# A change to a kernel

A Trainium2 kernel in raw Bass. Each change is traced through the code before it is run; then its result is given, and at the end why.

## The inputs

From the reference program:

~~~python
kernel_name = 'mk_gnn_preln_d2_gnn_r8_50e8cd'
~~~

The reference program's inputs, by name, type and shape:

~~~text
x: float32 [12500, 128]
src: int32 [212500]
dst: int32 [212500]
edge_attr_128: float32 [212500, 128]
L0_gnn_Wq: float32 [128, 128]
L0_gnn_bq: float32 [128]
L0_gnn_Wk: float32 [128, 128]
L0_gnn_bk: float32 [128]
L0_gnn_Wv: float32 [128, 128]
L0_gnn_bv: float32 [128]
L0_gnn_Ws: float32 [128, 128]
L0_gnn_bs: float32 [128]
L0_gnn_Wg: float32 [384, 1]
L0_gnn_bg: float32 [1]
L0_gnn_gamma: float32 [128]
L0_gnn_beta: float32 [128]
L0_gnn_alpha: float32 []
L1_gnn_W_src: float32 [128, 128]
L1_gnn_W_dst: float32 [128, 128]
L1_gnn_W_edge: float32 [128, 128]
L1_gnn_attn_src: float32 [4, 32]
L1_gnn_attn_dst: float32 [4, 32]
L1_gnn_attn_edge: float32 [4, 32]
~~~

## The kernel

This version passes the check below. Parts that the changes do not touch are left out, as marked.

~~~python
from contextlib import ExitStack
import numpy as np
import concourse.bass as bass
from concourse import mybir
from concourse.alu_op_type import AluOpType as ALU
ACT = mybir.ActivationFunctionType
AX = mybir.AxisListType.X
F32 = mybir.dt.float32
I32 = mybir.dt.int32
BF16 = mybir.dt.bfloat16
P = 128
D = 128
H = 4
HD = D // H
GT = 4
NS = 4
CT = P // H
EPS = 1e-5
# ... lines 19 to 25 stand in the diff
def build(nc, A, n_nodes, n_edges):
    NT, ET = sizes(n_nodes, n_edges)
    NP = NT * P
    EP = ET * P
    G = ET // GT
    C = ET // CT
    ST = ET // P
    SL = ST * P
    assert G % 4 == 0 and G >= 12 and ET * H == C * P and C % GT == 0 and NP + NT <= 2 * ET * H and 7 * SL <= NP
    def dram(name, shape, dt=F32):
        return nc.dram_tensor(name, shape, dt, kind="Internal").ap()
    qv_table = dram("qv_table", (NP, 2 * D))
    ks_table = dram("ks_table", (NP, 2 * D))
    hs_table = dram("hs_table", (NP, D + H))
    ed_table = dram("ed_table", (NP, 3 * H), BF16)
    gathered = dram("gathered", (G, P, GT * D))
    rows_out = [dram(f"rows_out{n}", (ET * H, P)) for n in range(2)]
    rows_in = [dram(f"rows_in{n}", (ET * H, P)) for n in range(2)]
    with ExitStack() as ctx:
        def sb(name, shape, dt=F32):
            return ctx.enter_context(nc.sbuf_tensor(name, shape, dt))
        phase_sems = []
        def sem(name):
            phase_sems.append(nc.alloc_semaphore(name=name))
            return phase_sems[-1]
        def phase(program, *args):
            program(*args)
            nc.clear_and_free_semaphores(phase_sems)
            nc.all_engine_barrier()
            phase_sems.clear()
        def sems(name, n):
            return [sem(f"{name}{i}") for i in range(n)]
        X = sb("X", [P, NT, D])
        SUM = sb("SUM", [P, NP])
        W = sb("W", [P, 2 * ET * H])
        W1, W2 = W[:, 0:ET * H], W[:, ET * H:2 * ET * H]
        REL = sb("REL", [P, ET])
        z_agg = W[:, NP:NP + NT]
        SRC = sb("SRC", [P, ET], I32)
# ... lines 65 to 71 stand in the diff
                self.at = 0
            def __call__(self, n):
                self.at += n
                assert self.at <= SCR.shape[1], self.at
                return SCR[:, self.at - n:self.at]
        def chained(eng, s):
            count = [0]
            def link(ins):
                count[0] += 1
                ins.then_inc(s, 1)
                eng.wait_ge(s, count[0])
            return link
        def wait(eng, s, value):
            if not isinstance(value, int) or value > 0:
                eng.wait_ge(s, value)
        def done(eng, s, i, k, each=1, less=0):
            n = len(s)
            wait(eng, s[k % n], (i * (4 // n) + k // n + 1) * each - less)
        def loop(eng, n, body):
            body(0)
            if n > 1:
                with eng.Fori(1, n) as i:
                    body(i)
        def loop_ahead(eng, n, body):
            body(0, False)
            if n > 2:
# ... lines 98 to 105 stand in the diff
            return t[:, bass.ds(start, n)]
        def setup():
            s_load, s_const, s_iota, s_first = sem("set_load"), sem("set_const"), sem("set_iota"), sem("set_first")
# ... lines 109 to 115 stand in the diff
                    sp.dma_start(SRC[:, :], A["src_tiles"]).then_inc(s_load, 16)
                    sp.dma_start(dst_i, A["dst_tiles"]).then_inc(s_load, 16)
                    sp.dma_start(first_i, A["tile_first"].partition_broadcast(P)).then_inc(s_load, 16)
                    for c in range(2):
                        ts = slice(c * NT // 2, (c + 1) * NT // 2)
                        sp.dma_start(X[:, ts, :], A["x"].rearrange("(t p) d -> p t d", p=P)[:, ts, :]).then_inc(s_load, 16)
                    sp.wait_ge(s_load, 5 * 16)
# ... lines 123 to 129 stand in the diff
                @block.vector
                def _(dve):
                    link = chained(dve, s_chain)
                    dve.wait_ge(s_iota, 1)
                    link(nc.vector.tensor_copy(iota_row[:, :], iota_i))
                    dve.wait_ge(s_const, 2)
                    link(nc.vector.tensor_copy(ident_b[:, :], ident[:, :]))
                    dve.wait_ge(s_load, 5 * 16)
                    link(nc.vector.tensor_tensor(REL[:, :], dst_i, first_i, ALU.subtract))
        def moments(link, st, mean, dev, var, s_var):
            link(nc.vector.tensor_tensor(mean, st[:, :, 1], st[:, :, 4], ALU.add))
            link(nc.vector.tensor_scalar(mean, mean, 0.5, None, ALU.mult))
            link(nc.vector.tensor_tensor(dev, st[:, :, 1], st[:, :, 4], ALU.subtract))
            link(nc.vector.tensor_scalar(dev, dev, 0.5, None, ALU.mult))
            link(nc.vector.tensor_tensor(dev, dev, dev, ALU.mult))
            link(nc.vector.tensor_tensor(var, st[:, :, 2], st[:, :, 5], ALU.add))
            link(nc.vector.tensor_scalar(var, var, 1.0 / D, EPS, ALU.mult, ALU.add))
            nc.vector.tensor_tensor(var, var, dev, ALU.add).then_inc(s_var, 1)
        def norm_stats(name, stats, scale_out, shift_out, tmp):
            s_stats, s_chain, s_var, s_std = (sem(f"{name}_{x}") for x in ("stats", "chain", "var", "std"))
            st = stats.rearrange("p (t k) -> p t k", k=6)
            with nc.Block() as block:
                @block.vector
                def _(dve):
                    link = chained(dve, s_chain)
                    def step_dve(i):
                        for k in range(NS):
                            t = bass.ds(i * NS + k, 1)
# ... lines 158 to 171 left out
        def node_tables(layer):
            name = f"t{layer}"
            width = 4 * D if layer == 0 else 2 * D
            carve = Carve()
            stats, tmp = carve(6 * NT), carve(3 * NT)
            scale, shift = carve(NT), carve(NT)
            weights, extra = carve(width), carve(width)
            h, hT = ([carve(D) for _ in range(NS)] for _ in range(2))
# ... lines 180 to 182 left out
            s_w = sem(f"{name}_weights")
            s_h, s_T, s_hT, s_mm, s_out, s_stored, s_free = (
                sems(f"{name}_{x}", NS) for x in ("h", "T", "hT", "mm", "out", "stored", "free"))
            s_prod = sem(f"{name}_prod")
# ... lines 187 to 190 left out
            else:
# ... lines 192 to 196 left out
                s_split, s_parts = sem(f"{name}_split"), sem(f"{name}_parts")
            each = 16 * (2 if layer == 0 else 1)
            with nc.Block() as block:
                @block.sync
                def _(sp):
                    for to, of in loads:
                        sp.dma_start(to, of).then_inc(s_w, 16)
                    def step_sp(i):
                        for s in range(NS):
                            wait(sp, s_out[s], i + 1)
# ... lines 207 to 216 left out
                def _(act):
                    def normalise(t, s):
                        nc.scalar.activation(h[s], X[:, bass.ds(t, 1), :].rearrange("p a d -> p (a d)"),
                                             ACT.Relu, bias=cols(shift, t, 1), scale=cols(scale, t, 1)).then_inc(s_h[s], 1)
                    for s in range(NS):
                        normalise(s, s)
                    def step_act(i, last):
                        for s in range(NS):
                            wait(act, s_T[s], i + 1)
                            wait(act, s_mm[s], i)
                            nc.scalar.copy(hT[s], psum[s][:, 0:D]).then_inc(s_hT[s], 1)
# ... lines 228 to 231 left out
                def _(pe):
                    pe.wait_ge(s_w, len(loads) * 16)
                    for s in range(NS):
                        pe.wait_ge(s_h[s], 1)
                        nc.tensor.transpose(psum[s][:, 0:D], h[s], ident[:, :]).then_inc(s_T[s], 1)
                    def step_pe(i, last):
                        for s in range(NS):
                            wait(pe, s_hT[s], i + 1)
                            if not last:
                                wait(pe, s_h[s], i + 2)
                                nc.tensor.transpose(psum[s][:, 0:D], h[s], ident[:, :]).then_inc(s_T[s], 1)
                            wait(pe, s_free[s], i)
                            nc.tensor.matmul(psum[NS + s][:, 0:width], hT[s], weights, start=True, stop=True).then_inc(s_mm[s], 1)
                    loop_ahead(pe, NT // NS, step_pe)
                @block.vector
                def _(dve):
                    dve.wait_ge(s_w, len(loads) * 16)
                    def step_dve(i):
                        for s in range(NS):
                            bank, o = psum[NS + s], out[s]
                            wait(dve, s_mm[s], i + 1)
                            wait(dve, s_stored[s], i * each)
                            if layer == 0:
                                nc.vector.tensor_tensor(o, bank[:, :], extra, ALU.add).then_inc(s_out[s], 1)
                                wait(dve, s_out[s], i + 1)
                                dve.sem_inc(s_free[s], 1)
                            else:
                                at = X[:, bass.ds(i * NS + s, 1), :].rearrange("p a d -> p (a d)")
                                nc.vector.tensor_copy(o[:, 0:D], bank[:, 0:D])
                                nc.vector.tensor_tensor(at, at, bank[:, D:2 * D], ALU.add)
                                wait(dve, s_out[s - 1], i + (s > 0))
                                nc.vector.tensor_tensor(prod, bank[:, 0:2 * D], extra, ALU.mult).then_inc(s_free[s], 1)
                                wait(dve, s_free[s], i + 1)
                                by_head = prod.rearrange("p (a d) -> p a d", d=HD)
                                nc.vector.tensor_reduce(cols(e_dst, (i * NS + s) * H, H), by_head[:, H:2 * H, :], AX, ALU.add)
                                nc.vector.tensor_reduce(o[:, D:D + H], by_head[:, 0:H, :], AX, ALU.add).then_inc(s_out[s], 1)
                    loop(dve, NT // NS, step_dve)
                    if layer == 1:
                        dve.wait_ge(s_out[NS - 1], NT // NS)
                        left = e_dst.rearrange("p (t h) -> p t h", h=H)
                        for q in range(3):
                            nc.vector.tensor_copy(parts[:, :, q, :], left).then_inc(s_split, 1)
                            if q < 2:
                                dve.wait_ge(s_split, 2 * q + 1)
                                nc.vector.tensor_tensor(left, left, parts[:, :, q, :], ALU.subtract).then_inc(s_split, 1)
                                dve.wait_ge(s_split, 2 * q + 2)
        def pass_a(layer):
# ... lines 279 to 285 left out
            carve = Carve()
            got = [carve(GT * row) for _ in range(4)]
            def carve_hot(n):
                return carve(n) if layer == 0 else carve(n // 2).bitcast(BF16)
            window = [carve_hot(GT * win) for _ in range(4)]
            onehot, onehotT = ([carve_hot(GT * P) for _ in range(2)] for _ in range(2))
            turned = [psum[s][:, :] if layer == 0 else psum[s][:, 0:GT * P // 2].bitcast(BF16) for s in range(2)]
            work = [carve(GT * D if layer == 0 else 3 * GT * H) for _ in range(2)]
            index = [carve(GT).bitcast(I32) for _ in range(4)]
            xe = [carve(GT * P) for _ in range(4)] if layer == 1 else None
            if layer == 1:
                w_edge, blockdiag, w4 = carve(D), carve(H), carve(H)
            turn = carve(2)[0:1, :]
            first = SUM[0:1, 0:ET].bitcast(I32)
            s_first, s_prep, s_w4, s_zero, s_turn = (sem(f"{name}_{x}") for x in ("first", "prep", "w4", "zero", "turn"))
            s_index, s_got, s_kept, s_used = (sems(f"{name}_{x}", 4) for x in ("index", "got", "kept", "used"))
            s_win, s_side = (sems(f"{name}_{x}", 4) for x in ("window", "side"))
            s_hot, s_T, s_hotT, s_log = (sems(f"{name}_{x}", 2) for x in ("onehot", "T", "onehotT", "logits"))
            if layer == 1:
                s_xe, s_part = sems(f"{name}_xedge", 4), sems(f"{name}_part", 2)
            with nc.Block() as block:
                @block.sync
                def _(sp):
                    sp.dma_start(first, A["tile_first"]).then_inc(s_first, 16)
                    if layer == 1:
                        sp.dma_start(SRC[:, :], A["src_tiles"]).then_inc(s_first, 16)
                    if layer == 1:
                        sp.dma_start(w_edge, A["W_edge"]).then_inc(s_prep, 16)
                        sp.wait_ge(s_zero, 1)
                        for h in range(H):
                            sp.dma_start(blockdiag[h * HD:(h + 1) * HD, h:h + 1],
# ... lines 317 to 323 stand in the diff
                            for j in range(GT):
                                sp.dma_start(window[k][:, j * win:(j + 1) * win], wtable[bass.ds(starts[k * GT + j], P), :]).then_inc(s_win[k], 16)
                            if layer == 1:
                                sp.dma_start(xe[k], A["xe_T"][:, bass.ds(g * GT * P, GT * P)]).then_inc(s_xe[k], 16)
                    loop(sp, G // 4, step_sp)
                @block.scalar
                def _(act):
                    def stage_index(i, k):
                        nc.scalar.copy(index[k % 4], cols(SRC, (i * 4 + k) * GT, GT)).then_inc(s_index[k % 4], 1)
                    act.wait_ge(s_first, 16 * (1 + layer))
                    for k in range(4):
                        stage_index(0, k)
                    def step_act(i, last):
                        for k in range(4):
                            done(act, s_T, i, k)
                            done(act, s_side, i, k - 2)
                            nc.scalar.copy(onehotT[k % 2], turned[k % 2]).then_inc(s_hotT[k % 2], 1)
                            done(act, s_got, i, k, 16 * GT)
                            kept = got[k].rearrange("p (t d) -> p t d", t=GT)[:, :, feat:feat + D]
                            to = gathered[bass.ds(i * 4 + k, 1), :, :].rearrange("a p (t d) -> (a p) t d", t=GT)
                            act.dma_start(to, kept).then_inc(s_kept[k], 16)
                            if not last:
# ... lines 346 to 350 left out
                def _(pool):
                    nc.gpsimd.memset(turn[:, 0:1], 0.0).then_inc(s_turn, 1)
                    pool.wait_ge(s_turn, 1)
                    def step_pool(i):
                        for k in range(4):
                            wait(pool, s_turn, i * 4 + k + 1)
                            done(pool, s_index, i, k)
                            done(pool, s_used, i, k - 4)
                            done(pool, s_kept, i, k - 4, 16)
                            nc.gpsimd.tensor_tensor(turn[:, 1:2], turn[:, 0:1], turn[:, 0:1], ALU.add).then_inc(s_turn, 1)
                            for j in range(GT):
                                pool.indirect_dma_start(out=got[k][:, j * row:(j + 1) * row], out_offset=None, in_=table,
                                                        in_offset=bass.IndirectOffsetOnAxis(ap=index[k][:, j:j + 1], axis=0)).then_inc(s_got[k], 16)
                    loop(pool, G // 4, step_pool)
                @block.tensor
                def _(pe):
                    if layer == 1:
                        pe.wait_ge(s_prep, 5 * 16)
                        nc.tensor.matmul(psum[4][:, 0:H], w_edge, blockdiag, start=True, stop=True).then_inc(s_w4, 1)
                        pe.wait_ge(s_w4, 2)
                    def transposes(i, k):
                        done(pe, s_hot, i, k)
                        done(pe, s_hotT, i, k - 2)
                        for j in range(GT):
                            last = nc.tensor.transpose(turned[k % 2][:, j * P:(j + 1) * P], onehot[k % 2][:, j * P:(j + 1) * P], eye[:, :])
                        last.then_inc(s_T[k % 2], 1)
                    def side(i, k):
                        done(pe, s_hotT, i, k)
                        done(pe, s_win, i, k, 16 * GT)
                        done(pe, s_used, i, k - 2)
                        bank, s = psum[2 + k % 2], k % 2
                        if layer == 1:
                            done(pe, s_xe, i, k, 16)
                        for j in range(GT):
                            hot = onehotT[s][:, j * P:(j + 1) * P]
                            if layer == 0:
                                last = nc.tensor.matmul(bank[:, j * D:(j + 1) * D], hot, window[k][:, j * D:(j + 1) * D], start=True, stop=True)
                            else:
                                nc.tensor.matmul(bank[:, j * win:(j + 1) * win], hot, window[k][:, j * win:(j + 1) * win], start=True, stop=True)
                                last = nc.tensor.matmul(bank[:, GT * win + j * H:GT * win + (j + 1) * H], xe[k][:, j * P:(j + 1) * P], w4, start=True, stop=True)
                        last.then_inc(s_side[k], 1)
                    transposes(0, 0)
                    def step_pe(i, last):
                        for k in range(4):
                            if not (last and k == 3):
                                transposes(i, k + 1)
                            side(i, k)
                    loop_ahead(pe, G // 4, step_pe)
                @block.vector
                def _(dve):
                    if layer == 1:
                        nc.vector.memset(blockdiag, 0.0).then_inc(s_zero, 1)
                        dve.wait_ge(s_w4, 1)
                        nc.vector.tensor_copy(w4, psum[4][:, 0:H]).then_inc(s_w4, 1)
                    def one_hots(i, k):
# ... lines 406 to 412 stand in the diff
                        done(dve, s_log, i, k - 2)
                        rows = got[k].rearrange("p (t d) -> p t d", t=GT)
                        at, bank, w = (i * 4 + k) * GT * H, psum[2 + k % 2], work[k % 2]
                        if layer == 0:
                            nc.vector.tensor_tensor(w.rearrange("p (t d) -> p t d", t=GT), rows[:, :, 0:D],
                                                    bank[:, :].rearrange("p (t d) -> p t d", t=GT), ALU.mult).then_inc(s_used[k], 1)
                            done(dve, s_used, i, k)
                            nc.vector.tensor_reduce(cols(W1, at, GT * H), w.rearrange("p (a d) -> p a d", d=HD), AX, ALU.add).then_inc(s_log[k % 2], 1)
                        else:
                            w1, w2, e_dst = (w[:, n * GT * H:(n + 1) * GT * H] for n in range(3))
                            nc.vector.tensor_reduce(e_dst.rearrange("p (t h) -> p t h", t=GT),
                                                    bank[:, 0:GT * win].rearrange("p (t q h) -> p t h q", t=GT, q=3), AX, ALU.add).then_inc(s_part[k % 2], 1)
                            done(dve, s_part, i, k)
                            nc.vector.tensor_tensor(w2, e_dst, bank[:, GT * win:GT * (win + H)], ALU.add)
                            nc.vector.tensor_tensor(w1.rearrange("p (t h) -> p t h", t=GT), rows[:, :, D:D + H],
                                                    e_dst.rearrange("p (t h) -> p t h", t=GT), ALU.add).then_inc(s_used[k], 1)
                            done(dve, s_used, i, k)
                            nc.vector.scalar_tensor_tensor(cols(W1, at, GT * H), w1, SLOPE, w1, ALU.mult, ALU.max)
                            nc.vector.scalar_tensor_tensor(cols(W2, at, GT * H), w2, SLOPE, w2, ALU.mult, ALU.max).then_inc(s_log[k % 2], 1)
                    one_hots(0, 0)
                    def step_dve(i, last):
                        for k in range(4):
                            if not (last and k == 3):
# ... lines 436 to 438 left out
        def transpose_all(name, src, dst):
            half = GT // 2 * P
            stage = [SCR[:, SCR.shape[1] - (n + 1) * half:SCR.shape[1] - n * half] for n in range(2)]
            s_stage, s_T, s_copied = (sems(f"{name}_{x}", 2) for x in ("stage", "T", "copied"))
            with nc.Block() as block:
                @block.scalar
                def _(act):
                    def step_act(i):
                        for n in range(2):
                            wait(act, s_T[n], i)
                            nc.scalar.copy(stage[n], cols(src, (i * 2 + n) * half, half)).then_inc(s_stage[n], 1)
                    loop(act, C // GT, step_act)
                @block.tensor
                def _(pe):
                    def step_pe(i):
                        for n in range(2):
                            wait(pe, s_stage[n], i + 1)
                            wait(pe, s_copied[n], i)
                            for j in range(GT // 2):
                                last = nc.tensor.transpose(psum[n][:, j * P:(j + 1) * P], stage[n][:, j * P:(j + 1) * P], ident[:, :])
                            last.then_inc(s_T[n], 1)
                    loop(pe, C // GT, step_pe)
                @block.vector
                def _(dve):
                    def step_dve(i):
                        for n in range(2):
                            wait(dve, s_T[n], i + 1)
                            nc.vector.tensor_copy(cols(dst, (i * 2 + n) * half, half), psum[n][:, 0:half]).then_inc(s_copied[n], 1)
                    loop(dve, C // GT, step_dve)
        def edge_softmax(name, logits, scale):
            carve = Carve()
# ... lines 470 to 483 left out
            s_rows, s_idx, s_stored, s_chain, s_flags, s_Tflags, s_sub, s_exp, s_less, s_inv, s_weights, s_top = (
                sem(f"{name}_{x}") for x in ("rows", "idx", "stored", "chain", "flags", "Tflags", "sub", "exp", "less",
                                             "inv", "weights", "top"))
            s_heads, s_back = sems(f"{name}_heads", len(logits)), sem(f"{name}_back")
            s_ends, s_Tends, s_strips, s_Tstrips = (sems(f"{name}_{x}", 2) for x in ("ends", "Tends", "strips", "Tstrips"))
# ... lines 489 to 494 left out
            with nc.Block() as block:
# ... lines 496 to 581 left out
                def _(act):
                    for n in range(N):
                        act.wait_ge(s_sub, n + 1)
                        nc.scalar.activation(head[n], head[n], ACT.Exp, scale=scale).then_inc(s_exp, 1)
                @block.gpsimd
                def _(pool):
                    def less_top(n):
                        pool.wait_ge(s_top, n + 1)
                        nc.gpsimd.tensor_tensor(head[n], head[n], slots[n % 2 * 2], ALU.subtract).then_inc(s_sub, 1)
                    less_top(0)
                    for n in range(N):
                        bwd = slots[n % 2 * 2 + 1]
                        pool.wait_ge(s_Tends[TOTAL], n + 1)
                        nc.gpsimd.tensor_tensor(bwd, bwd, head[n], ALU.subtract).then_inc(s_less, 1)
# ... lines 596 to 600 left out
                def _(pe):
# ... lines 602 to 604 left out
                    def ends(kind, n):
                        pe.wait_ge(s_ends[kind], n + 1)
                        turn_ends(psum[2 * kind], slots[n % 2 * 2][:, SL - 1:SL], slots[n % 2 * 2 + 1][:, 0:1], s_Tends[kind])
                    def strips(kind, n):
                        pe.wait_ge(s_strips[kind], n + 1)
                        bank = psum[2 * kind + 1]
                        nc.tensor.transpose(bank[:, 0:1], strip_f[kind][0:1, 0:P], ident[0:1, 0:1])
                        nc.tensor.transpose(bank[:, 1:2], strip_b[kind][0:1, 1:P + 1], ident[0:1, 0:1]).then_inc(s_Tstrips[kind], 1)
                    pe.wait_ge(s_flags, 1)
                    turn_ends(psum[4], flags[:, 0:1], flags[:, 1:2], s_Tflags)
                    ends(MAX, 0)
                    strips(MAX, 0)
                    for n in range(N):
                        ends(TOTAL, n)
                        if n + 1 < N:
                            ends(MAX, n + 1)
                        strips(TOTAL, n)
                        if n + 1 < N:
                            strips(MAX, n + 1)
            for n, W in reversed(list(enumerate(logits))):
                transpose_all(f"{name}_in{n}", place[n], W)
        def pass_b(layer):
# ... lines 627 to 643 stand in the diff
            s_read = s_sum if layer == 0 else s_total
            full = msg if layer == 0 else total
# ... lines 646 to 652 stand in the diff
                        for k in range(4):
                            g = i * 4 + k
                            done(sp, s_msg, i, k - 4)
                            sp.dma_start(kept[k], gathered[bass.ds(g, 1), :, :].rearrange("a p n -> (a p) n")).then_inc(s_kept[k], 16)
                            if layer == 1:
                                done(sp, s_he, i, k - 4)
                                sp.dma_start(xe[k], A["xe_T"][:, bass.ds(g * GT * P, GT * P)]).then_inc(s_xe[k], 16)
                    loop(sp, G // 4, step_sp)
                by_head = lambda t: t.rearrange("p (a d) -> p a d", d=HD)
                def weights_of(t, i, k):
                    return cols(t, (i * 4 + k) * GT * H, GT * H).unsqueeze(2).broadcast_to([P, GT * H, HD])
                @block.scalar
# ... lines 665 to 674 stand in the diff
                            if not (last and k == 3):
# ... lines 676 to 682 stand in the diff
                    def step_pool(i):
                        for k in range(4):
                            done(pool, s_kept, i, k, 16)
                            done(pool, s_read, i, k - 2, 1 + layer)
                            nc.gpsimd.tensor_tensor(by_head(msg[k % 2]), by_head(kept[k]), weights_of(W1, i, k), ALU.mult).then_inc(s_msg[k], 1)
                    loop(pool, G // 4, step_pool)
                @block.tensor
                def _(pe):
                    def edges(i, k):
                        done(pe, s_xe, i, k, 16)
                        done(pe, s_me, i, k - 2, 2)
                        for j in range(GT):
                            last = nc.tensor.matmul(psum[4 + k % 2][:, j * D:(j + 1) * D], xe[k % 4][:, j * P:(j + 1) * P], w_edge_T, start=True, stop=True)
                        last.then_inc(s_he[k % 4], 1)
                    if layer == 1:
                        pe.wait_ge(s_first, 32)
                    if layer == 1:
                        edges(0, 0)
                        edges(0, 1)
                    def step_pe(i, last_turn):
                        for k in range(4):
                            if layer == 1 and not (last_turn and k >= 2):
# ... lines 705 to 714 stand in the diff
                def _(dve):
# ... lines 716 to 721 stand in the diff
                        if n == 0:
                            done(dve, s_he, i, k)
                            done(dve, s_sum, i, k - 2)
                        at = ((i * 4 + k) * 2 + n) * GT * H // 2
                        weights = cols(W2, at, GT * H // 2).unsqueeze(2).broadcast_to([P, GT * H // 2, HD])
                        nc.vector.tensor_tensor(halves(total[k % 2], n), halves(psum[4 + k % 2], n), weights, ALU.mult).then_inc(s_me[k % 2], 1)
                    def all_messages(i, k, n):
                        if n == 0:
                            done(dve, s_msg, i, k)
# ... lines 731 to 755 stand in the diff
            wg2, wg3, wg_agg = carve(1), carve(1), carve(1)
            s_wg, s_diff = sem(f"{name}_wg"), sem(f"{name}_diff")
            s_stage, s_T, s_copied = (sems(f"{name}_{x}", NS) for x in ("stage", "T", "copied"))
            with nc.Block() as block:
                if not onto_x:
                    @block.sync
                    def _(sp):
                        for n, to in ((1, wg2), (2, wg3)):
                            sp.dma_start(to, A["Wg"][n * D:(n + 1) * D, :]).then_inc(s_wg, 16)
                        sp.wait_ge(s_wg, 2 * 16)
                @block.scalar
                def _(act):
                    def step_act(i):
                        for s in range(NS):
                            wait(act, s_T[s], i)
                            nc.scalar.copy(stage[s], cols(SUM, (i * NS + s) * P, P)).then_inc(s_stage[s], 1)
                    loop(act, NT // NS, step_act)
                @block.tensor
                def _(pe):
                    if not onto_x:
                        pe.wait_ge(s_diff, 1)
                    def step_pe(i):
                        for s in range(NS):
                            wait(pe, s_stage[s], i + 1)
                            wait(pe, s_copied[s], i)
                            if not onto_x:
                                nc.tensor.matmul(psum[s][:, P:P + 1], stage[s], wg_agg, start=True, stop=True)
                            nc.tensor.transpose(psum[s][:, 0:P], stage[s], ident[:, :]).then_inc(s_T[s], 1)
                    loop(pe, NT // NS, step_pe)
                @block.vector
                def _(dve):
                    if not onto_x:
                        dve.wait_ge(s_wg, 2 * 16)
                        nc.vector.tensor_tensor(wg_agg, wg2, wg3, ALU.subtract).then_inc(s_diff, 1)
                    def step_dve(i):
                        for s in range(NS):
                            wait(dve, s_T[s], i + 1)
                            if onto_x:
                                x = X[:, bass.ds(i * NS + s, 1), :].rearrange("p a d -> p (a d)")
                                nc.vector.tensor_tensor(x, x, psum[s][:, 0:P], ALU.add).then_inc(s_copied[s], 1)
                            else:
                                nc.vector.tensor_copy(cols(z_agg, i * NS + s, 1), psum[s][:, P:P + 1])
                                nc.vector.tensor_copy(cols(SUM, (i * NS + s) * P, P), psum[s][:, 0:P]).then_inc(s_copied[s], 1)
                    loop(dve, NT // NS, step_dve)
        def gate_and_norm():
            n = max(n for n in range(1, NT) if NT % n == 0 and 2 * n * D <= SCR.shape[1] * 2 // 3)
            CH = NT // n
            U = max(u for u in range(1, 6) if n % u == 0)
            carve = Carve()
            tmp = [carve(n * D) for _ in range(2)]
            wg, gamma, beta = carve(3 * D), carve(D), carve(D)
            z, dev, var, mean, scale, shift = (carve(NT) for _ in range(6))
# ... lines 808 to 810 left out
            s_load, s_chain, s_wg, s_prod, s_dot, s_diff, s_z, s_e, s_var, s_std, s_affine, s_norm, s_scaled, s_rst, s_x = (
                sem(f"g_{x}") for x in ("load", "chain", "wg", "prod", "dot", "diff", "z", "e", "var", "std",
                                        "affine", "norm", "scaled", "rst", "x"))
            s_stats = sem("g_stats")
# ... lines 815 to 819 left out
            with nc.Block() as block:
                @block.sync
                def _(sp):
                    for to, of in ((wg, A["Wg"].rearrange("n a -> (n a)")), (gamma, A["gamma"]), (beta, A["beta"]), (alpha, A["alpha"]), (neg_bg, A["bg"])):
                        sp.dma_start(to, of.partition_broadcast(P)).then_inc(s_load, 16)
# ... lines 825 to 827 left out
                def _(pool):
                    pt = nc.gpsimd.tensor_tensor
                    wg_skip = wg[:, 0:D]
                    def front(c):
# ... lines 832 to 835 left out
                        pt(skip[:, columns(c)], skip[:, columns(c)], SUM[:, columns(c)], ALU.subtract).then_inc(s_diff, 1)
                    def scaled(c):
                        rows = t3(SUM[:, columns(c)])
                        pool.wait_ge(s_norm, (c + 1) * n)
                        pt(rows, rows, over(gamma), ALU.mult).then_inc(s_scaled, 1)
                    def onto_x(c):
                        rows = SUM[:, columns(c)]
                        pool.wait_ge(s_rst, c + 1)
                        x = X[:, tiles(c), :].rearrange("p t d -> p (t d)")
                        pt(x, x, rows, ALU.add).then_inc(s_x, 1)
# ... lines 846 to 854 left out
                def _(act):
                    def gate(c):
                        act.wait_ge(s_z, c + 1)
                        nc.scalar.activation(z[:, tiles(c)], z[:, tiles(c)], ACT.Exp, scale=-1.0).then_inc(s_e, 1)
                    gate(0)
                    for c in range(CH):
# ... lines 861 to 863 left out
                        with act.Fori(c * n // U, (c + 1) * n // U) as i:
                            for j in range(U):
                                t = i * U + j
                                rows = cols(SUM, t * D, D)
                                nc.scalar.activation(rows, rows, ACT.Identity, bias=cols(shift, t, 1), scale=cols(scale, t, 1)).then_inc(s_norm, 1)
# ... lines 869 to 871 left out
                def _(dve):
                    link, v = chained(dve, s_chain), nc.vector
                    dve.wait_ge(s_load, 6 * 16)
                    v.tensor_tensor(wg[:, 0:D], wg[:, 0:D], wg[:, 2 * D:3 * D], ALU.add).then_inc(s_wg, 1)
                    def dots(c):
                        ts = tiles(c)
                        dve.wait_ge(s_prod, c + 1)
                        v.tensor_reduce(z[:, ts], t3(tmp[c % 2]), AX, ALU.add).then_inc(s_dot, 1)
                        dve.wait_ge(s_dot, c + 1)
                        v.scalar_tensor_tensor(z[:, ts], z[:, ts], neg_bg, z_agg[:, ts], ALU.add, ALU.add).then_inc(s_z, 1)
                    def front(c):
                        ts, rows, diff = tiles(c), SUM[:, columns(c)], skip[:, columns(c)]
# ... lines 884 to 889 left out
                        with dve.Fori(c * n // U, (c + 1) * n // U) as i:
                            for j in range(U):
                                v.bn_stats(cols(stats, (i * U + j) * 6, 6), cols(SUM, (i * U + j) * D, D)).then_inc(s_stats, 1)
# ... lines 893 to 897 left out
                        v.scalar_tensor_tensor(shift[:, ts], mean[:, ts], -1.0, scale[:, ts], ALU.mult, ALU.mult).then_inc(s_affine, 1)
                    def back(c):
                        rows, low = SUM[:, columns(c)], skip[:, columns(c)]
# ... lines 901 to 903 left out
                        v.scalar_tensor_tensor(rows, rows, 0.0, low, ALU.max, ALU.add).then_inc(s_rst, 1)
# ... lines 905 to 912 left out
        def store():
            s_stored = sem("o_stored")
            whole, rest = n_nodes // P, n_nodes % P
            with nc.Block() as block:
                @block.sync
                def _(sp):
                    sp.dma_start(A["out"][0:whole * P, :].rearrange("(t p) d -> p t d", p=P), X[:, 0:whole, :]).then_inc(s_stored, 16)
                    if rest:
                        sp.dma_start(A["out"][whole * P:n_nodes, :], X[0:rest, whole, :]).then_inc(s_stored, 16)
# ... lines 922 to 935 left out
def kernel(x, src, dst, edge_attr_128, L0_gnn_Wq, L0_gnn_bq, L0_gnn_Wk, L0_gnn_bk, L0_gnn_Wv, L0_gnn_bv,
# ... lines 937 to 940 left out
    n_nodes, n_edges = x.shape[0], src.shape[0]
    NT, ET = sizes(n_nodes, n_edges)
# ... lines 943 to 957 left out
        "tile_first": dst_pad.reshape(ET, P)[:, 0].reshape(1, ET),
# ... lines 959 to 966 left out
    ins, A = {}, {}
    for name, a in arrays.items():
        a = np.ascontiguousarray(a)
        ins[f"in_{name}"] = a
        A[name] = nc.dram_tensor(f"in_{name}", a.shape, mybir.dt.from_np(a.dtype), kind="ExternalInput").ap()
    A["out"] = nc.dram_tensor("out", (n_nodes, D), F32, kind="ExternalOutput").ap()
# ... lines 973 to 975 left out
~~~

## The check

Each version is built for the chip and then run in the instruction-level simulator with its race detector on. The run must end, and the outputs must be finite and agree with the reference within bounds. A version can fail by a data race, a semaphore race, a deadlock, NaN or inf, wrong values, a read of memory that it has not written, or a refusal by the build. The simulator fills memory that was never written with NaN and refuses most reads of bytes that still belong to an earlier tile.

## Change 1, to the kernel above

~~~diff
--- before.py
+++ after.py
@@ -19,7 +19,7 @@
 SLOPE = 0.2
 BIG = 1e30
 def sizes(n_nodes, n_edges):
-    node_tiles = -(-(n_nodes + P + 1) // P)
+    node_tiles = -(-(n_nodes + 2 * P) // P)
     node_tiles += -node_tiles % NS
     unit = P * P
     return node_tiles, -(-n_edges // unit) * P
@@ -65,7 +65,7 @@
         SCR = sb("SCR", [P, 9472])
         ident = sb("ident", [P, P])
         ident_b = sb("ident_b", [P, P], BF16)
-        iota_row = sb("iota_row", [P, P])
+        iota_row = sb("iota_row", [P, 2 * P])
         psum = [ctx.enter_context(nc.psum_tensor(f"bank{i}", [P, 512], F32)) for i in range(8)]
         class Carve:
             def __init__(self):
@@ -98,8 +98,8 @@
                 with eng.Fori(1, n - 1) as i:
                     body(i, False)
             body(n - 1, True)
-        def window_starts(eng, engine, first, i):
-            return nc.values_load_multi_w_load_instructions(first[0:1, bass.ds(i * 4 * GT, 4 * GT)], engines=[engine],
+        def window_starts(engine, first, at, n):
+            return nc.values_load_multi_w_load_instructions(first[0:1, bass.ds(at, n)], engines=[engine],
                                                             min_val=0, max_val=n_nodes,
                                                             skip_runtime_bounds_check_because="every dst is a node, or the padding's row")[1]
         def cols(t, start, n):
@@ -109,7 +109,7 @@
             s_chain = sem("set_chain")
             dst_i = SUM[:, 0:ET].bitcast(I32)
             first_i = SUM[:, ET:2 * ET].bitcast(I32)
-            iota_i = SUM[:, 2 * ET:2 * ET + P].bitcast(I32)
+            iota_i = SUM[:, 2 * ET:2 * ET + 2 * P].bitcast(I32)
             with nc.Block() as block:
                 @block.sync
                 def _(sp):
@@ -123,7 +123,7 @@
                 @block.gpsimd
                 def _(pool):
                     pool.memset(ident[:, :], 0.0).then_inc(s_const, 1)
-                    pool.iota(iota_i, pattern=[[1, P]], base=0, channel_multiplier=0).then_inc(s_iota, 1)
+                    pool.iota(iota_i, pattern=[[1, 2 * P]], base=0, channel_multiplier=0).then_inc(s_iota, 1)
                     pool.wait_ge(s_const, 1)
                     pool.affine_select(out=ident[:, :], in_=ident[:, :], compare_op=ALU.not_equal, fill=1.0,
                                        base=0, pattern=[[-1, P]], channel_multiplier=1).then_inc(s_const, 1)
@@ -317,7 +317,7 @@
                                          A["attn_edge"][h:h + 1, :].rearrange("a d -> d a")).then_inc(s_prep, 16)
                     sp.wait_ge(s_first, 16 * (1 + layer))
                     def step_sp(i):
-                        starts = window_starts(sp, mybir.EngineType.SP, first, i)
+                        starts = window_starts(mybir.EngineType.SP, first, i * 4 * GT, 4 * GT)
                         for k in range(4):
                             g = i * 4 + k
                             done(sp, s_side, i, k - 4)
@@ -406,7 +406,7 @@
                         done(dve, s_T, i, k - 2)
                         rel = cols(REL, (i * 4 + k) * GT, GT).unsqueeze(2).broadcast_to([P, GT, P])
                         nc.vector.tensor_tensor(onehot[k % 2].rearrange("p (t n) -> p t n", t=GT), rel,
-                                                iota_row[:, :].unsqueeze(1).broadcast_to([P, GT, P]), ALU.is_equal).then_inc(s_hot[k % 2], 1)
+                                                iota_row[:, 0:P].unsqueeze(1).broadcast_to([P, GT, P]), ALU.is_equal).then_inc(s_hot[k % 2], 1)
                     def logits(i, k):
                         done(dve, s_side, i, k)
                         done(dve, s_got, i, k, 16 * GT)
@@ -627,17 +627,25 @@
             name = f"b{layer}"
             carve = Carve()
             kept = [carve(GT * D) for _ in range(4)]
-            onehot, msg = ([carve(GT * P) for _ in range(2)] for _ in range(2))
-            apart = [carve(GT * P) for _ in range(2)]
+            PAIRS = GT // 2
+            msg = [carve(GT * P) for _ in range(2)]
+            onehot = [carve(3 * PAIRS * P) for _ in range(2)]
+            narrow = lambda t, q: t[:, q * P:(q + 1) * P]
+            wide = lambda t, q: t[:, (PAIRS + 2 * q) * P:(PAIRS + 2 * q + 2) * P]
+            hot_width = (1 if layer == 0 else 3) * PAIRS * P
+            apart = [carve(hot_width) for _ in range(2)]
             if layer == 1:
                 xe, total = ([carve(GT * P) for _ in range(n)] for n in (4, 2))
                 w_edge_T = carve(D)
-            first = SRC[0:1, :]
+            first = SRC[0:1, :].rearrange("p (a two) -> p a two", two=2)[:, :, 0]
+            of_pairs = lambda t: t[:, :].rearrange("p (a two) -> p a two", two=2)
+            firsts, shift = of_pairs(SRC), SCR[:, SCR.shape[1] - ET // 2:]
             s_first = sem(f"{name}_first")
             s_kept = sems(f"{name}_kept", 4)
             s_msg = sems(f"{name}_msg", 4)
             s_hot, s_sum, s_apart = (sems(f"{name}_{x}", 2) for x in ("onehot", "sum", "apart"))
-            s_add, s_zero = (sem(f"{name}_{x}") for x in ("add", "zero"))
+            s_wide = sems(f"{name}_wide", 2) if layer == 0 else None
+            s_add, s_zero, s_rel = (sem(f"{name}_{x}") for x in ("add", "zero", "rel"))
             if layer == 1:
                 s_xe, s_he = (sems(f"{name}_{x}", 4) for x in ("xedge", "hedge"))
                 s_me, s_total = (sems(f"{name}_{x}", 2) for x in ("msgedge", "total"))
@@ -646,7 +654,7 @@
             with nc.Block() as block:
                 @block.sync
                 def _(sp):
-                    sp.dma_start(first, A["tile_first"]).then_inc(s_first, 16)
+                    sp.dma_start(SRC[:, :], A["tile_first"].partition_broadcast(P)).then_inc(s_first, 16)
                     if layer == 1:
                         sp.dma_start(w_edge_T, A["W_edge_T"]).then_inc(s_first, 16)
                     def step_sp(i):
@@ -665,10 +673,13 @@
                 def _(act):
                     def distances(i, k):
                         done(act, s_hot, i, k - 2)
-                        for j in range(GT):
-                            last = nc.scalar.activation(apart[k % 2][:, j * P:(j + 1) * P], iota_row[:, :], ACT.Abs, scale=-1.0,
-                                                        bias=cols(REL, (i * 4 + k) * GT + j, 1))
+                        for q in range(PAIRS):
+                            for j, part, n in ((0, narrow, P), (1, wide, 2 * P)):
+                                if j == 0 or layer == 1:
+                                    last = nc.scalar.activation(part(apart[k % 2], q), iota_row[:, 0:n], ACT.Abs, scale=-1.0,
+                                                                bias=cols(REL, (i * 4 + k) * GT + 2 * q + j, 1))
                         last.then_inc(s_apart[k % 2], 1)
+                    act.wait_ge(s_rel, 1)
                     distances(0, 0)
                     def step_act(i, last):
                         for k in range(4):
@@ -676,7 +687,7 @@
                                 distances(i, k + 1)
                             done(act, s_apart, i, k)
                             done(act, s_sum, i, k - 2)
-                            nc.scalar.activation(onehot[k % 2], apart[k % 2], ACT.Relu, scale=-1.0, bias=1.0).then_inc(s_hot[k % 2], 1)
+                            nc.scalar.activation(onehot[k % 2][:, 0:hot_width], apart[k % 2], ACT.Relu, scale=-1.0, bias=1.0).then_inc(s_hot[k % 2], 1)
                     loop_ahead(act, G // 4, step_act)
                 @block.gpsimd
                 def _(pool):
@@ -705,10 +716,13 @@
                                 edges(i, k + 2)
                             done(pe, s_hot, i, k)
                             done(pe, s_msg, i, k) if layer == 0 else done(pe, s_total, i, k, 2)
-                            wait(pe, s_add, (i * 4 + k - 1) * GT)
-                            for j in range(GT):
-                                last = nc.tensor.matmul(psum[k % 2][:, j * P:(j + 1) * P], full[k % 2][:, j * D:(j + 1) * D],
-                                                        onehot[k % 2][:, j * P:(j + 1) * P], start=True, stop=True)
+                            if layer == 0:
+                                done(pe, s_wide, i, k)
+                            wait(pe, s_add, (i * 4 + k - 1) * PAIRS)
+                            for q in range(PAIRS):
+                                window, rows = psum[k % 2][:, 2 * q * P:2 * (q + 1) * P], full[k % 2]
+                                nc.tensor.matmul(window, rows[:, (2 * q + 1) * D:(2 * q + 2) * D], wide(onehot[k % 2], q), start=True, stop=False)
+                                last = nc.tensor.matmul(window[:, 0:P], rows[:, 2 * q * D:(2 * q + 1) * D], narrow(onehot[k % 2], q), start=False, stop=True)
                             last.then_inc(s_sum[k % 2], 1)
                     loop_ahead(pe, G // 4, step_pe)
                 @block.vector
@@ -716,6 +730,11 @@
                     nc.vector.memset(SUM[:, :], 0.0).then_inc(s_zero, 1)
                     dve.wait_ge(s_zero, 1)
                     dve.wait_ge(s_first, 32 if layer == 1 else 16)
+                    nc.vector.tensor_tensor(shift, firsts[:, :, 1], firsts[:, :, 0], ALU.subtract).then_inc(s_zero, 1)
+                    dve.wait_ge(s_zero, 2)
+                    second = of_pairs(REL)[:, :, 1]
+                    nc.vector.tensor_tensor(second, second, shift, ALU.add).then_inc(s_rel, 1)
+                    dve.wait_ge(s_rel, 1)
                     def halves(t, n):
                         return by_head(t[:, n * GT * D // 2:(n + 1) * GT * D // 2])
                     def edge_messages(i, k, n):
@@ -731,25 +750,31 @@
                         done(dve, s_me, i, k, 2, 1 - n)
                         t = halves(total[k % 2], n)
                         nc.vector.tensor_tensor(t, t, halves(msg[k % 2], n), ALU.add).then_inc(s_total[k % 2], 1)
-                    def add(i, k, j, starts):
-                        t = (i * 4 + k) * GT + j
-                        wait(dve, s_add, t)
-                        w = SUM[:, bass.ds(starts[k * GT + j], P)]
-                        nc.vector.tensor_tensor(w, w, psum[k % 2][:, j * P:(j + 1) * P], ALU.add).then_inc(s_add, 1)
-                    between = [(edge_messages, 0), (edge_messages, 1), (all_messages, 0), (all_messages, 1)]
-                    if layer == 1:
-                        for k in range(2):
-                            for step, n in between:
-                                step(0, k, n)
+                    def wide_one_hots(i, k, n):
+                        done(dve, s_sum, i, k - 2)
+                        rel = cols(REL, (i * 4 + k) * GT, GT).rearrange("p (a two) -> p a two", two=2)[:, :, 1:2].broadcast_to([P, PAIRS, 2 * P])
+                        nc.vector.tensor_tensor(onehot[k % 2][:, PAIRS * P:].rearrange("p (a n) -> p a n", n=2 * P), rel,
+                                                iota_row[:, :].unsqueeze(1).broadcast_to([P, PAIRS, 2 * P]), ALU.is_equal).then_inc(s_wide[k % 2], 1)
+                    def add(i, k, q, starts):
+                        wait(dve, s_add, (i * 4 + k) * PAIRS + q)
+                        w = SUM[:, bass.ds(starts[k * PAIRS + q], 2 * P)]
+                        nc.vector.tensor_tensor(w, w, psum[k % 2][:, 2 * q * P:2 * (q + 1) * P], ALU.add).then_inc(s_add, 1)
+                    between = [[(wide_one_hots, 0)], []] if layer == 0 else [[(edge_messages, 0), (edge_messages, 1)], [(all_messages, 0), (all_messages, 1)]]
+                    for k in range(2):
+                        for step, n in between[0] + between[1]:
+                            step(0, k, n)
                     def step_dve(i, last):
-                        starts = window_starts(dve, mybir.EngineType.DVE, first, i)
+                        starts = window_starts(mybir.EngineType.DVE, first, i * 4 * PAIRS, 4 * PAIRS)
                         for k in range(4):
                             done(dve, s_sum, i, k)
-                            for j, (step, n) in enumerate(between):
-                                add(i, k, j, starts)
-                                if layer == 1 and not (last and k >= 2):
-                                    step(i, k + 2, n)
+                            for q in range(PAIRS):
+                                add(i, k, q, starts)
+                                if not (last and k >= 2):
+                                    for step, n in between[q]:
+                                        step(i, k + 2, n)
                     loop_ahead(dve, G // 4, step_dve)
+                    if layer == 0:
+                        nc.vector.tensor_tensor(second, second, shift, ALU.subtract).then_inc(s_rel, 1)
         def sums_to_rows(name, onto_x):
             carve = Carve()
             stage = [carve(P) for _ in range(NS)]
~~~

### Trace

1. Hunks in order.
- `sizes`: `n_nodes + 2 * P` replaces `n_nodes + P + 1`; touches NT and NP.
- `iota_row` becomes [P, 2P]; `iota_i` and the `pool.iota` pattern grow to match.
- `window_starts` takes an offset and a count; the call in `pass_a` is rewritten.
- `pass_a` slices `iota_row[:, 0:P]`.
- `pass_b` carves: `onehot` is 768 columns, `apart` is `hot_width`, and there is a new `shift = SCR[:, SCR.shape[1] - ET // 2:]`. New semaphores are `s_wide` and `s_rel`.
- `pass_b` sync: `tile_first` is broadcast into all of SRC.
- `pass_b` scalar: distances per pair, after a wait on `s_rel`.
- `pass_b` tensor: two matmuls per pair into a 256-column PSUM window.
- `pass_b` vector: shift and REL adjustment, `wide_one_hots`, 256-column adds, and a restore of REL in layer 0.

2. Sizes. A window may start at n_nodes and covers 2P rows, so NP >= n_nodes + 2P is what is needed, and the new formula gives that. The iota occupies SUM columns 2·ET to 2·ET + 256, after `dst_i` and `first_i`; since NP >= 7·SL = 7·ET, it fits. The copy in `setup` is full width on both sides. `pass_a` takes only the first 128 columns. These hunks close.

3. `window_starts` in `pass_a` passes `i * 4 * GT, 4 * GT`, the same range as before. In `pass_b` it passes `i * 8, 8` over a step-2 view of SRC row 0, which holds the even tiles' starts; `starts[k * PAIRS + q]` runs from 0 to 7. How the loader treats a strided view is not printed.

4. SRC is now overwritten on every partition. Does layer 1 still get its sources? `pass_a` with layer 1 issues `sp.dma_start(SRC[:, :], A["src_tiles"])` and the scalar engine waits `16 * (1 + layer)` = 32 before staging an index. Closed.

5. PSUM. For q=0 the wide matmul has `start=True` over columns 0–255, then the narrow one has `start=False` over 0–127 and adds, because the bits are set. For q=1, `start=True` clears the bits of the whole bank but not the data, as the Trainium skill states for PSUM; pair 0 receives no further matmul, so its sums stand. Bank reuse: the PE waits for `(g - 1) * PAIRS` adds, which means groups 0 to g-2 are added, and bank g%2 last held g-2. Closed.

6. Layer 0 one-hots. ACT writes `onehot[:, 0:256]`, signalled by `s_hot`; DVE writes columns 256–767, signalled by `s_wide`; the PE waits for both. Before the write for group g, both writers wait for `s_sum` of g-2. For i=0, k=0 the value is (0 + (-1) + 1) = 0, so there is no wait; for k=2 it is 1. Closed.

7. REL in layer 0. `second` gets `+ shift` before `s_rel` reaches 1. ACT reads only even columns in layer 0 (`j == 0 or layer == 1`). The final subtraction follows every add, which needed `s_sum`, which needed each `s_wide`. Restored exactly, since these are small integers. Is `shift` still intact by then? That depends on the SCR layout.

8. SCR in layer 0: `kept` 4·512 = 2048; `msg` 1024, to 3072; `onehot` 2·768 = 1536, to 4608; `apart` 2·256, to 5120. `shift` begins at 9472 - ET/2. For ET up to 8704 there is no overlap. Closed for plausible sizes.

9. SCR in layer 1: `kept` to 2048; `msg` to 3072; `onehot` to 4608; `apart` with `hot_width` 768, to 6144; `xe` 4·512, to 8192; `total[0]` 8192–8703; `total[1]` 8704–9215; `w_edge_T` 9216–9343. Only 128 columns remain, so `shift` is clear of the carves only when ET/2 <= 128, that is ET <= 256. The carve's assertion does not see `shift`, because it is sliced from SCR directly.

10. What is ET? `sizes` makes ET = 128·m. The assertion requires 7·ET <= NP and NP + NT <= 8·ET, so 7m <= NT and 129·NT <= 1024·m, with NT a multiple of 4. For m=1, NT must lie in 7..7; for m=2, in 14..15; for m=3, in 21..23. None holds a multiple of 4. For m=4, NT=28 works. So any size that builds has ET >= 512, ET/2 >= 256, and `shift` starts at 9216 or lower. It covers `w_edge_T` entirely, and for larger ET part of `total` as well.

11. Who touches those bytes in layer 1? SP loads `w_edge_T` with `.then_inc(s_first, 16)`. DVE clears SUM, waits `s_first` at 32, and then runs `nc.vector.tensor_tensor(shift, firsts[:, :, 1], firsts[:, :, 0], ALU.subtract)`. The DMA has landed by then, so the loaded weights are overwritten by tile shifts. Nothing reloads them.

12. The PE reads `w_edge_T` in `edges(0, 0)`. Its waits are `pe.wait_ge(s_first, 32)`, `done(pe, s_xe, 0, 0, 16)`, and `done(pe, s_me, 0, -2, 2)`, whose value is (0 - 1 + 1)·2 = 0, so no wait. None involves `s_zero` or `s_rel`. `edges(0, 1)` is the same. DVE's write waits for nothing from the PE. So the PE's read and DVE's write of columns 9216–9343 are both released by `s_first` and otherwise unordered. The engines synchronise only through semaphores, as the Trainium skill's architecture page says. This is a data race.

13. Even if the detector were silent, every later `edges` call would multiply by shifts in place of `W_edge_T`: finite wrong values. `total` overlapping `shift` is DVE-only and comes after `s_rel`, so it adds nothing.

14. The remaining waits: `between[q]` keeps the order edge 0, edge 1, all 0, all 1; `edges(i, k + 2)` still precedes the matmuls of k, so no cycle appears. Whether the size assertion still holds after NT may grow by 4 depends on n_nodes and is not worked out here.

15. Ranking: the unordered PE read against the DVE write of the same SCR columns in `pass_b(1)` holds on every schedule and every legal ET. Wrong values would follow from the same overlap. A refused assertion is only possible. The forecast is a data race.

Verdict before the run: it fails with a data race (chance of passing: 4 in 100).

### Result

The version failed with a data race.

~~~text
RaceCondition: Single-core race (core 0)
WRITE(SCR) without proper synchronization with prior op READ(SCR) which is PE instruction #11005, but this WRITE is only synchronized with PE instructions through #10997.
Prior Instruction I-7396 :  PE Matmult out=[dt.float32@bank5_set+384:[[512, 128], [1, 128]]] in=[dt.float32@SCR_set+9216:[[9472, 128], [1, 128]], dt.float32@SCR_set+7040:[[9472, 128], [1, 128]]] start_tensor_calc=True stop_tensor_calc=True tile_size=(128, 128) tile_position=(0, 0)  update:S[b1_hedge1]++1
Current Instruction I-7585 : DVE TensorTensor wait:S[b1_first]>=32 out=[dt.float32@SCR_set+8640:[[9472, 128], [1, 832]]] in=[dt.int32@SRC_set+1:[[1664, 128], [2, 832]], dt.int32@SRC_set:[[1664, 128], [2, 832]]] op=AluOpType.subtract  update:S[b1_zero]++1
~~~

## Trying a fix

Step 12 found it: PE instruction #11005 is the last matmul of `edges(0, 1)`, reading `w_edge_T` at SCR+9216; DVE's `shift` write covers 8640 to 9471, since ET is 1664. Layer 1 needs space elsewhere: SUM is free until its memset, which can follow the REL addition.

~~~diff
--- before.py
+++ after.py
@@ -640,5 +640,6 @@
             first = SRC[0:1, :].rearrange("p (a two) -> p a two", two=2)[:, :, 0]
             of_pairs = lambda t: t[:, :].rearrange("p (a two) -> p a two", two=2)
-            firsts, shift = of_pairs(SRC), SCR[:, SCR.shape[1] - ET // 2:]
+            firsts = of_pairs(SRC)
+            shift = SCR[:, SCR.shape[1] - ET // 2:] if layer == 0 else SUM[:, 0:ET // 2]
             s_first = sem(f"{name}_first")
             s_kept = sems(f"{name}_kept", 4)
@@ -728,12 +729,12 @@
                 @block.vector
                 def _(dve):
-                    nc.vector.memset(SUM[:, :], 0.0).then_inc(s_zero, 1)
-                    dve.wait_ge(s_zero, 1)
                     dve.wait_ge(s_first, 32 if layer == 1 else 16)
                     nc.vector.tensor_tensor(shift, firsts[:, :, 1], firsts[:, :, 0], ALU.subtract).then_inc(s_zero, 1)
-                    dve.wait_ge(s_zero, 2)
+                    dve.wait_ge(s_zero, 1)
                     second = of_pairs(REL)[:, :, 1]
                     nc.vector.tensor_tensor(second, second, shift, ALU.add).then_inc(s_rel, 1)
                     dve.wait_ge(s_rel, 1)
+                    nc.vector.memset(SUM[:, :], 0.0).then_inc(s_zero, 1)
+                    dve.wait_ge(s_zero, 2)
                     def halves(t, n):
                         return by_head(t[:, n * GT * D // 2:(n + 1) * GT * D // 2])
~~~

In layer 1 `shift` no longer touches SCR, so `w_edge_T` and `total` stay whole. The memset waits for the REL addition to finish reading SUM, and every later add waits for the memset. Layer 0 keeps `shift` from column 8640, above its carves that end at 5120, for the final subtraction. The added risk is small; a second fault in the layer 1 pair matmuls or one-hots, which the race could have hidden, weighs more. Chance of passing: 87 in 100.

The patched version passed the check.

The pass confirms that the unordered pair on SCR+9216 is gone and that no second fault of layer 1 trips the check; it settles nothing about the chip. The patch cures the fault: `shift` leaves the carves' columns in layer 1. Reuse of SUM needs the memset after `s_rel` there. Layer 0, whose `shift` stays in SCR, takes the same later memset without needing it, and still slices SCR past the carve assertion.

## Why change 1 failed

The rule is the Trainium skill's: engines are ordered only by semaphores, and two waits released by the same `s_first` count do not order a PE read against a DVE write. Before the change, `pass_b` took its SCR columns only through `Carve`, which hands out disjoint ranges, so `w_edge_T` had no second owner.

A chip would be harmed: the code never reloads `w_edge_T` within the phase, so later `edges` calls multiply by tile shifts even if the first reads win the race.

The trace in hindsight. The forecast before the run of change 1 was right. Step 12 decided it, on the column sums of step 9 and the bound of step 10; the message names a pair from `edges(0, 1)`, which step 12 covers.

Step 13 is false in "`total` overlapping `shift` is DVE-only": the PE reads `total` through `full = msg if layer == 0 else total`. That read waits for `s_total`, raised by DVE after it has used `shift`, so no further fault follows. Step 13's wrong values were not run; the patched version lacks the overlap in layer 1.

Step 3 left the strided view in the loader open and step 14 the size assertion. The patched version keeps both lines and passes, so both doubts are settled for the check.

To carry over. When a change slices a scratch tensor directly beside a bump allocator, add up the carves for each layer and compare their end with the slice's start, then list who else uses the overlapped columns and what orders them.
